# A change to a kernel

A Trainium2 kernel in raw Bass. Each change is traced through the code before it is run; then its result is given, and at the end why.

## The inputs

The reference program's inputs, by name, type and shape:

~~~text
x: float32 [4, 128, 512]
ctx_1024: float32 [4, 2048, 512]
_lenS2: int32 [4]
L0_xattn_Wq: float32 [512, 1024]
L0_xattn_Wk: float32 [512, 1024]
L0_xattn_Wv: float32 [512, 1024]
L0_xattn_Wo: float32 [1024, 512]
L0_xattn_q_norm_w: float32 [64]
L0_xattn_k_norm_w: float32 [64]
L0_attn_w_qkv: float32 [512, 3, 16, 64]
L0_attn_b_qkv: float32 [3, 16, 64]
L0_attn_w_out: float32 [16, 64, 512]
L0_attn_b_out: float32 [512]
L0_ffn_w_gate: float32 [1536, 512]
L0_ffn_w_up: float32 [1536, 512]
L0_ffn_w_down: float32 [512, 1536]
~~~

## The kernel

This version passes the check below. Parts that the changes do not touch are left out, as marked.

~~~python
from contextlib import ExitStack
import concourse.bass as bass
from concourse import mybir
F32 = mybir.dt.float32
F32R = mybir.dt.float32r
F16 = mybir.dt.float16
BF16 = mybir.dt.bfloat16
I32 = mybir.dt.int32
ALU = mybir.AluOpType
ACT = mybir.ActivationFunctionType
AX_X = mybir.AxisListType.X
ABSMAX = bass.bass_isa.ReduceOp.absmax
P = 128
B = 4
D = 512
KD = D // P
S = 2048
HEADS, HD = 16, 64
E = HEADS * HD
# ... lines 20 to 23 left out
CHUNKS = S // CHUNK
UNITS = HALVES * B
GROUPS = HEADS // 2
PROJS = B * GROUPS * CHUNKS
PARTS = 2 * PROJS
SCORE_LAG, EXP_LAG, PV_LAG = 7, 15, 18
# ... lines 30 to 32 left out
W_FIRST, W_EVERY, W_BATCH = 2, 3, PIECES // B
SIDE_COLS = (0, 2, 1, 3, 4, 5)
DRAINED = 8 + 4 * len(SIDE_COLS)
SIDES = DRAINED + 8
S_FIRST, S_EVERY, S_BATCH = 5, 4, 14
X_AT = (-1, 11, 15, 19)
Q_LOAD = 5
BQK_AT = 52
# ... lines 41 to 47 stand in the diff
FF = 1536
KF = FF // P
BLOCK = 32
LN_EPS = 1e-5
RMS_EPS = 1e-5
C_UP, W_UP = 256.0, 8192.0
CW = 1.0 / (C_UP * W_UP)
Q_UP, K_UP, V_UP, P_UP = 32.0, 1024.0, 16.0, 4096.0
W2_UP = 16.0
# ... lines 57 to 65 left out
def program(nc, x, ctx_t, lens, wq, wk, wv, wo, q_norm, k_norm, w_qkv, b_qkv, w_out, b_out,
            w_gate, w_up, w_down, out):
    with ExitStack() as whole:
        of_stage = [None, []]
        def sb(name, shape, dt, ctx=whole):
            return ctx.enter_context(nc.sbuf_tensor(name, shape, dt))
        def sems(ctx, names):
            handles = [nc.alloc_semaphore(n) for n in names.split()]
            if ctx is not of_stage[0]:
                of_stage[:] = [ctx, []]
                def give_back(held=of_stage[1]):
                    nc.clear_and_free_semaphores(held)
                    nc.all_engine_barrier()
                ctx.callback(give_back)
            of_stage[1].extend(handles)
            return handles
        pair = [whole.enter_context(nc.psum_tensor(f"pair{i}", [P, 4, 256], F32)) for i in range(2)]
        bank = [pair[i // 2][:, 2 * (i % 2):2 * (i % 2) + 2, :].rearrange("p a n -> p (a n)") for i in range(4)]
        bank += [whole.enter_context(nc.psum_tensor(f"bank{i}", [P, 512], F32)) for i in range(4, 8)]
# ... lines 85 to 90 left out
        side_kept = nc.dram_tensor("side_kept", [SIDES, P, 2 * D], F16, kind="Internal").ap()
        x_tops, bqk = sb("x_tops", [P, B], F32), sb("bqk", [P, HEADS], F32)
        raws = sb("raws", [P, CTX_RAWS * D], F32)
        ctx_raw = [raws[:, i * D:(i + 1) * D].rearrange("p (k s) -> p k s", k=KD) for i in range(CTX_RAWS)]
        xt = raws[:, :].bitcast(F16).rearrange("p (a k s) -> p a k s", a=2, k=KD)
        arena = sb("arena", [P, 8 * KD * E], F16)
        wkv_hi, wkv_lo = (arena[:, 8192 * i:8192 * (i + 1)].rearrange("p (k g n) -> p k g n", k=KD, g=GROUPS)
                          for i in range(2))
# ... lines 99 to 105 stand in the diff
        side_in = sems(whole, " ".join(f"side_in{i}" for i in range(DRAINED // 4)))
        ot_in = sems(whole, "ot_in0 ot_in1")
        xt_in = sems(whole, " ".join(f"xt_in{i}" for i in range(B)))
        wt_in = sems(whole, " ".join(f"wt_in{i}" for i in range(PIECES // WGROUP)))
# ... lines 110 to 115 stand in the diff
        wd = sb("wd", [P, KF // KD, 2, KD, KD, P], F16)
        feed_forward(nc, sems, sb, bank, locals(), out)
def project(nc, to, x_hi, x_lo, w_hi, w_lo, between=None):
    n = len(x_hi)
    for k in range(n):
        if between:
            between(k)
        nc.tensor.matmul(to, x_hi[k], w_hi[k], start=(k == 0), stop=False)
        nc.tensor.matmul(to, x_hi[k], w_lo[k], start=False, stop=False)
        mm = nc.tensor.matmul(to, x_lo[k], w_hi[k], start=False, stop=(k == n - 1))
    return mm
def cross_attention(nc, sems, sb, bank, g):
    with ExitStack() as c:
        half_neg, wkv_hi, wkv_lo, ctx_raw, ctx_hi, ctx_lo = (
# ... lines 130 to 137 stand in the diff
        q_stack = sb("q_stack", [P, 2, HH, HD], F16, c)
        q_turned = ot[:, 1, 0, :, :].rearrange("p (a h) q -> p a h q", a=2)
        xt0 = [ot[:, 2 + i, :, :, :].rearrange("p a h q -> p (a h q)").rearrange("p (k s) -> p k s", k=KD) for i in range(2)]
# ... lines 141 to 144 left out
        qk_norm = sb("qk_norm", [P, 2, HD], F32, c)
# ... lines 146 to 157 left out
        k_n = sb("k_n", [P, TILES, 2, HD], F32, c)
        k_lh = [sb(f"k_lh{i}", [P, 2, CHUNK], F16, c) for i in range(2)]
        kt = [sb(f"kt{i}", [P, 2 * TILES, P], F16, c) for i in range(KTS)]
        v_hi = [sb(f"v_hi{i}", [P, TILES, 2, VW], F16, c) for i in range(VS)]
        v_lo = [sb(f"v_lo{i}", [P, TILES, 2, VW], F16, c) for i in range(VS)]
        probs = [sb(f"probs{i}", [P, CHUNK], F32, c) for i in range(PROBS)]
        p_parts = [sb(f"p_parts{i}", [P, 2, CHUNK], F16, c) for i in range(PTS)]
# ... lines 165 to 171 stand in the diff
        chunk_max = [sb(f"chunk_max{i}", [P, CHUNKS], F32, c) for i in range(2)]
        head_max = [sb(f"head_max{i}", [P, 1], F32, c) for i in range(2)]
        neg_max = [sb(f"neg_max{i}", [P, 1], F32, c) for i in range(4)]
        NB = D // BLOCK
        q_st = [sb(f"q_now{i}", [P, 2, P], F16, c) for i in range(QS)]
        w_raw = [sb(f"ffn_raw{i}", [P, NB, BLOCK], F32, c) for i in range(2)]
        w_parts = g["row_parts"]
        w_turned = [sb(f"ffn_turned{i}", [P, 2 * KD, P], F16, c) for i in range(2)]
# ... lines 180 to 196 left out
        side_kept_done = sems(c, "side_kept0 side_kept1")
# ... lines 198 to 206 left out
        lens_in, ready, lens_done, left_done, mask_done = sems(c, "lens_in ready lens_done left_done mask_done")
        item_hi_done, item_lo_done, proj_done = sems(c, "item_hi_done item_lo_done proj_done")
        k_sq_done, k_ms_done, k_rinv_done, k_n_done, k_hi_done, k_lo_done = sems(
# ... lines 210 to 212 left out
        v_hi_done, v_lo_done = sems(c, "v_hi_done v_lo_done")
# ... lines 214 to 223 left out
        def part(lag, slot):
            n = slot - lag
            return n if 0 <= n < PARTS else None
# ... lines 227 to 262 left out
        def pair_of_scores(slot):
# ... lines 264 to 266 left out
            return d if 0 < d < PROJS and not odd else None
        def scores_read(slot):
            if slot == SCORE_LAG + 2:
                return [0, 1]
            n = slot - SCORE_LAG - 1
# ... lines 272 to 281 stand in the diff
            b, at = divmod(slot - lag, 2 * CHUNKS * GROUPS)
            j, at = divmod(at - S_FIRST, S_EVERY)
            return S_BATCH * (b - 1) + j if at == 0 and 0 <= j < S_BATCH and 1 <= b < B and S_BATCH * (b - 1) + j < SIDES else None
        def side_rows(j):
            if j < GROUPS:
                return g["wo"][j * P:(j + 1) * P, :]
            if j >= DRAINED:
                return g["w_out"][(j - DRAINED) * P:(j - DRAINED + 1) * P, :]
            n, k = SIDE_COLS[(j - GROUPS) // KD], (j - GROUPS) % KD
            return g["w_qkv"][k * P:(k + 1) * P, n * D:(n + 1) * D]
        def side_home(j):
            if j < GROUPS:
                return wo_at[:, :, j, :]
            n, k = SIDE_COLS[(j - GROUPS) // KD], (j - GROUPS) % KD
            return w_qkv_at[:, :, k, n * D:(n + 1) * D]
        def weight(lag, slot):
            b, at = divmod(slot - lag, 2 * CHUNKS * GROUPS)
            j, at = divmod(at - 2 * W_FIRST - (6 if b == 0 else 0), 2 * W_EVERY)
# ... lines 300 to 306 left out
        def _(sp):
# ... lines 308 to 314 left out
            for i, n in enumerate(("q_norm", "k_norm")):
                sp.dma_start(qk_norm[:, i, :], g[n].partition_broadcast(P)).then_inc(norm_in, 16)
            sp.dma_start(lens_i[:, :], g["lens"].partition_broadcast(P)).then_inc(lens_in, 16)
            for slot in range(-1, LAST):
# ... lines 319 to 344 left out
                if (m := q_unit(5, slot)) is not None:
                    if m == 1:
                        sp.wait_ge(s_done, CHUNKS)
                    if m == 5:
                        sp.wait_ge(q_in[GROUPS // 2 % QS], 16 * (GROUPS // 2 // QS + 1))
# ... lines 350 to 356 left out
                u, at = divmod(slot - Q_LOAD, 8)
# ... lines 358 to 384 left out
                if (j := side(4, slot)) is not None:
                    sp.wait_ge(side_lo_done, j + 1)
                    sp.dma_start(side_kept[j], side_parts[j % 2][:, :, :].rearrange("p a n -> p (a n)")).then_inc(
                        side_kept_done[j % 2], 16)
                if (u := whole_unit(4, slot)) is not None:
                    sp.wait_ge(ol_done, u + 1)
                    sp.dma_start_transpose(ot[:, u // GROUPS, :, u % GROUPS, :],
                                           o_parts[u % 2][:, :, :].rearrange("p a n -> p (a n)")).then_inc(ot_in[u % 2], 16)
                if (b := batch_at(5, slot)) is not None:
                    sp.wait_ge(item_lo_done, len(item_list))
# ... lines 395 to 406 stand in the diff
        @block.gpsimd
        def _(pool):
            nc.gpsimd.memset(half_neg[:, :], -0.5).then_inc(consts, 1)
            nc.gpsimd.memset(k_sq[:, :, :, HD:HD + 1], (K_UP * CW) ** -2 * RMS_EPS).then_inc(consts, 1)
# ... lines 411 to 416 left out
            def x_low(b):
                pool.wait_ge(xh0_done, b + 1)
                nc.gpsimd.tensor_tensor(x_parts[:, 1, :], x_rows[:, :], x_parts[:, 0, :], ALU.subtract).then_inc(xl0_done, 1)
            nc.gpsimd.memset(zeros[:, :], 0.0).then_inc(zero_done, 1)
            nc.gpsimd.iota(key_no[:, :], [[1, CHUNK]], base=0, channel_multiplier=0,
                           allow_small_or_imprecise_dtypes=True).then_inc(ready, 1)
            for i in range(VS):
                nc.gpsimd.memset(v_hi[i][:, :, :, HD:VW], 1.0).then_inc(ready, 1)
                nc.gpsimd.memset(v_lo[i][:, :, :, HD:VW], 0.0).then_inc(ready, 1)
# ... lines 426 to 430 left out
            for t in (ident, ident16):
                nc.gpsimd.affine_select(out=t[:, :], in_=t[:, :], compare_op=ALU.not_equal, fill=1.0, base=0,
                                        pattern=[[-1, P]], channel_multiplier=1).then_inc(consts, 1)
            for slot in range(LAST):
                if slot == BQK_AT + 8:
                    pool.wait_ge(bqk_in[0], 32)
                    nc.gpsimd.tensor_scalar(bqk[:, :], bqk[:, :], W2_UP, None, ALU.mult).then_inc(bqk_in[1], 1)
                if (n := part(EXP_LAG + 1, slot)) is not None:
                    pool.wait_ge(p_hi_done, n + 1)
                    nc.gpsimd.tensor_tensor(p_parts[n % PTS][:, 1, :], probs[n % PROBS][:, :], p_parts[n % PTS][:, 0, :],
                                            ALU.subtract).then_inc(p_lo_done, 1)
                d = slot // 2 - 1
                if slot % 2 == 0 and 0 <= d - 1 < PROJS:
                    pool.wait_ge(k_hi_done, d)
                    nc.gpsimd.tensor_tensor(k_lh[(d - 1) % 2][:, 1, :], k_n[:, :, :, :].rearrange("p t h e -> p (t h e)"),
                                            k_lh[(d - 1) % 2][:, 0, :], ALU.subtract).then_inc(k_lo_done, 1)
                if slot % 2 == 0 and 0 <= d < PROJS:
                    pool.wait_ge(k_ms_done, d + 1)
                    wait(pool, k_n_done, d - 1)
                    nc.gpsimd.tensor_tensor(k_rinv[d % 2][:, :], k_ms[d % 2][:, :], half_neg[:, 0:2 * TILES],
                                            ALU.pow).then_inc(k_rinv_done, 1)
                if (m := q_unit(2, slot)) is not None:
# ... lines 453 to 457 left out
                    nc.gpsimd.tensor_tensor(q_sq, q_rinv[m % 2][:, :].unsqueeze(2).to_broadcast([P, HH, HD]),
                                            norm_w[:, :].unsqueeze(1).to_broadcast([P, HH, HD]), ALU.mult).then_inc(q_rw_done, 1)
# ... lines 460 to 463 left out
                if (j := weight(3, slot)) is not None:
                    pool.wait_ge(w_inv_done, j + 1)
                    pool.wait_ge(w_up_done, j + 1)
                    nc.gpsimd.tensor_tensor(w_raw[j % 2][:, :, :], w_raw[j % 2][:, :, :],
                                            w_inv[:, :].unsqueeze(2).to_broadcast([P, NB, BLOCK]), ALU.mult).then_inc(w_div_done, 1)
                if (j := weight(5, slot)) is not None:
                    pool.wait_ge(w_int_done, j + 1)
                    nc.gpsimd.tensor_tensor(w_raw[j % 2][:, :, :], w_raw[j % 2][:, :, :],
                                            w_up[j % 2][:, :].unsqueeze(2).to_broadcast([P, NB, BLOCK]), ALU.mult).then_inc(w_deq_done, 1)
# ... lines 473 to 486 left out
        def _(act):
            def item_high(item):
# ... lines 489 to 496 left out
                nc.scalar.activation(item_at(0, item), ctx_raw[n % CTX_RAWS], ACT.Copy,
                                     scale=C_UP if kind == "c" else W_UP).then_inc(item_hi_done, 1)
# ... lines 499 to 503 left out
            for slot in range(-1, LAST):
                d = slot // 2 - 1
                if slot % 2 == 0 and 0 <= d < PROJS:
# ... lines 507 to 515 left out
                    nc.scalar.activation(v_hi[d % VS][:, :, :, 0:HD], v_of(d), ACT.Copy,
                                         scale=V_UP * CW).then_inc(v_hi_done, 1)
# ... lines 518 to 527 left out
                if (m := q_unit(1, slot)) is not None:
                    act.wait_ge(qp_done, m + 1)
                    wait(act, q_w_done, m)
                    nc.scalar.activation(q_sq, q_bank[:, :].rearrange("p (h e) -> p h e", h=HH), ACT.Square,
                                         scale=1.0 / W_UP).then_inc(q_sq_done, 1)
                if (m := q_unit(4, slot)) is not None:
                    act.wait_ge(q_w_done, m + 1)
                    wait(act, q_turned_in, 16 * m)
                    nc.scalar.activation(q_stack[:, 0, :, :], q_raw, ACT.Copy).then_inc(q_hi_done, 1)
                if (n := part(EXP_LAG, slot)) is not None:
# ... lines 538 to 542 left out
                    nc.scalar.activation(p_parts[n % PTS][:, 0, :], probs[n % PROBS][:, :], ACT.Copy).then_inc(p_hi_done, 1)
                if slot % 2 == 1 and 0 <= d < PROJS:
                    act.wait_ge(k_n_done, d + 1)
                    wait(act, kt_in[d % 2], 16 * (d // 2))
                    nc.scalar.activation(k_lh[d % 2][:, 0, :], k_n[:, :, :, :].rearrange("p t h e -> p (t h e)"),
                                         ACT.Copy).then_inc(k_hi_done, 1)
                if (j := weight(7, slot)) is not None:
                    act.wait_ge(w_deq_done, j + 1)
                    wait(act, w_turned_in[j % 2], 16 * (j // 2))
                    nc.scalar.activation(w_parts[j % 2][:, 0, :], w_raw[j % 2][:, :, :].rearrange("p a i -> p (a i)"),
                                         ACT.Copy).then_inc(w_hi_done, 1)
                if (j := side(2, slot)) is not None:
# ... lines 555 to 559 left out
                    wait(act, side_kept_done[j % 2], 16 * (j // 2))
                    nc.scalar.activation(side_parts[j % 2][:, 0, :], side_raw[j % 2][:, :], ACT.Copy,
                                         scale=W2_UP).then_inc(side_hi_done, 1)
                if (u := whole_unit(2, slot)) is not None:
                    act.wait_ge(o_done, u + 1)
                    wait(act, ot_in[u % 2], 16 * (u // 2))
                    nc.scalar.activation(o_parts[u % 2][:, 0, :], o_n[u % 2][:, :, :].rearrange("p h e -> p (h e)"),
                                         ACT.Copy).then_inc(oh_done, 1)
                if (b := batch_at(3, slot)) is not None:
                    act.wait_ge(xn_done, b + 1)
                    act.wait_ge(w_turned_in[b], 16 * PIECES // 2)
                    nc.scalar.activation(xn_parts[b % 2][:, 0, :], xn[b % 2], ACT.Copy).then_inc(xh_done, 1)
        @block.vector
        def _(dve):
            def item_low(item):
                n = no[item]
                dve.wait_ge(item_hi_done, n + 1)
                nc.vector.scalar_tensor_tensor(item_at(1, item), ctx_raw[n % CTX_RAWS], C_UP if item[0] == "c" else W_UP,
                                               item_at(0, item), ALU.mult, ALU.subtract).then_inc(item_lo_done, 1)
# ... lines 579 to 583 left out
            def x_normed(b):
                dve.wait_ge(rs0, b + 1)
                wait(dve, xl0_done, b)
                nc.vector.tensor_scalar(x_rows[:, :], resid[:, b, :], mean_var0[:, b, 0:1], rstd0[:, b:b + 1],
                                        ALU.subtract, ALU.mult).then_inc(x0_done, 1)
            def left_of_batches():
                dve.wait_ge(lens_in, 16)
                nc.vector.tensor_copy(lens_f[:, :], lens_i[:, :]).then_inc(lens_done, 1)
                dve.wait_ge(lens_done, 1)
                for k in range(CHUNKS):
                    nc.vector.tensor_scalar(left[:, :, k], lens_f[:, :], float(-CHUNK * k), None, ALU.add).then_inc(left_done, 1)
# ... lines 595 to 601 stand in the diff
                    nc.vector.reciprocal(o_rec[u % 2][:, :], o_new[:, :, HD]).then_inc(rec_done, 1)
                    dve.wait_ge(rec_done, u + 1)
                    wait(dve, ol_done, u - 1)
                    nc.vector.tensor_tensor(o_n[u % 2][:, :, :], o_new[:, :, 0:HD],
                                            o_rec[u % 2][:, :].unsqueeze(2).to_broadcast([P, 2, HD]), ALU.mult).then_inc(o_done, 1)
                for m in scores_read(slot):
                    u, k, h = m // 8, m % 8 // 2, m % 2
                    head, b = 2 * u + h, u // GROUPS
                    if u % GROUPS == 0 and h == 0:
                        if m == 0:
                            dve.wait_ge(ready, 1 + 2 * VS)
                        wait(dve, s_max_done, m)
                        nc.vector.tensor_scalar(mask[:, k, :], key_no[:, :], left[:, b, k:k + 1], NEG, ALU.is_ge,
                                                ALU.mult).then_inc(mask_done, 1)
# ... lines 616 to 621 left out
                    if k == CHUNKS - 1:
# ... lines 623 to 628 left out
                        nc.vector.tensor_scalar(neg_max[head % 4][:, :], head_max[h][:, :], -S_SCALE, LN_P_UP,
                                                ALU.mult, ALU.add).then_inc(neg_max_done, 1)
# ... lines 631 to 636 left out
                if slot % 2 == 1 and 0 <= d < PROJS:
# ... lines 638 to 640 left out
                    nc.vector.tensor_tensor(k_n[:, :, :, :], k_of(d),
                                            k_rinv[d % 2][:, :].rearrange("p (t h) -> p t h", h=2).unsqueeze(3).to_broadcast(
                                                [P, TILES, 2, HD]), ALU.mult).then_inc(k_n_done, 1)
                    nc.vector.scalar_tensor_tensor(v_lo[d % VS][:, :, :, 0:HD], v_of(d), V_UP * CW,
                                                   v_hi[d % VS][:, :, :, 0:HD], ALU.mult, ALU.subtract).then_inc(v_lo_done, 1)
# ... lines 646 to 651 left out
                if slot == 1:
                    dve.wait_ge(norm_in, 32)
                    nc.vector.scalar_tensor_tensor(norm_w[:, :], qk_norm[:, 0, :], Q_UP, qk_norm[:, 1, :], ALU.mult,
                                                   ALU.mult).then_inc(norm_done, 1)
# ... lines 656 to 669 left out
                if (m := q_unit(3, slot)) is not None:
                    dve.wait_ge(q_rw_done, m + 1)
                    wait(dve, q_lo_done, m)
                    nc.vector.tensor_tensor(q_raw, q_bank[:, :].rearrange("p (h e) -> p h e", h=HH), q_sq, ALU.mult).then_inc(q_w_done, 1)
                if (m := q_unit(4, slot)) is not None:
                    dve.wait_ge(q_hi_done, m + 1)
                    nc.vector.tensor_tensor(q_stack[:, 1, :, :], q_raw, q_stack[:, 0, :, :], ALU.subtract).then_inc(q_lo_done, 1)
                if (j := weight(2, slot)) is not None:
# ... lines 678 to 687 left out
                    nc.vector.reciprocal(w_inv[:, :], w_sc[:, :]).then_inc(w_inv_done, 1)
                    wait(dve, w_deq_done, j - 1)
                    nc.vector.tensor_scalar(w_up[j % 2][:, :], w_sc[:, :], W_UP, None, ALU.mult).then_inc(w_up_done, 1)
                if (j := weight(4, slot)) is not None:
                    dve.wait_ge(w_div_done, j + 1)
                    nc.vector.tensor_scalar(w_raw[j % 2][:, :, :], w_raw[j % 2][:, :, :], ROUND, ROUND, ALU.add,
                                            ALU.subtract).then_inc(w_int_done, 1)
                if (j := weight(9, slot)) is not None:
                    dve.wait_ge(w_hi_done, j + 1)
                    nc.vector.tensor_tensor(w_parts[j % 2][:, 1, :], w_raw[j % 2][:, :, :].rearrange("p a i -> p (a i)"),
                                            w_parts[j % 2][:, 0, :], ALU.subtract).then_inc(w_lo_done, 1)
# ... lines 699 to 703 left out
                if (j := side(3, slot)) is not None:
                    dve.wait_ge(side_hi_done, j + 1)
                    nc.vector.scalar_tensor_tensor(side_parts[j % 2][:, 1, :], side_raw[j % 2][:, :], W2_UP,
                                                   side_parts[j % 2][:, 0, :], ALU.mult, ALU.subtract).then_inc(side_lo_done, 1)
                if (b := batch_at(0, slot)) is not None:
                    dve.wait_ge(op_done, b + 1)
                    nc.vector.scalar_tensor_tensor(resid[:, b, :], bank[b][:, :], 1.0 / (V_UP * W2_UP), resid[:, b, :],
                                                   ALU.mult, ALU.add).then_inc(r_done, 1)
# ... lines 712 to 715 left out
                if (b := batch_at(2, slot)) is not None:
                    dve.wait_ge(rs, b + 1)
                    dve.wait_ge(w_lo_done, PIECES)
                    nc.vector.tensor_scalar(xn[b % 2], resid[:, b, :], mean_var[:, b, 0:1], rstd[:, b:b + 1],
                                            ALU.subtract, ALU.mult).then_inc(xn_done, 1)
        @block.tensor
        def _(pe):
            def values(slot):
                if (n := part(PV_LAG, slot)) is not None:
                    u, h, k = n // 8, n % 2, n % 8 // 2
                    at = CHUNKS * u + k
# ... lines 727 to 729 left out
                        pe.wait_ge(pt_copied, n - PE_TURNS + 1)
                    pe.wait_ge(v_lo_done, at + 1)
                    if n % 8 == 0:
# ... lines 733 to 739 stand in the diff
                        nc.tensor.matmul(to, hi, v_hi[at % VS][:, t, h, :], start=False, stop=False)
                        nc.tensor.matmul(to, hi, v_lo[at % VS][:, t, h, :], start=False, stop=False)
                        mm = nc.tensor.matmul(to, lo, v_hi[at % VS][:, t, h, :], start=False,
                                              stop=(n % 8 == 7 and t == TILES - 1))
                    mm.then_inc(pv_done, 1)
            for slot in range(LAST):
                d = slot // 2
                if d < PROJS:
                    b, group = d // CHUNKS // GROUPS, d // CHUNKS % GROUPS
                    if slot % 2 == 0:
                        wait(pe, k_n_done, d - 1)
                        wait(pe, v_lo_done, d - 1)
# ... lines 752 to 759 left out
                    mm.then_inc(proj_done, 1)
# ... lines 761 to 786 left out
                if PARTS + 1 <= slot < OUT_FIRST[0]:
                    pe.wait_ge(k_n_done, PROJS - 1)
                    pe.wait_ge(v_lo_done, PROJS - 1)
# ... lines 790 to 792 left out
                if (n := part(EXP_LAG + 2, slot)) is not None and n >= PE_TURNS:
# ... lines 794 to 797 left out
                    if n == PE_TURNS + 1:
                        pe.wait_ge(k_n_done, PROJS)
                        pe.wait_ge(v_lo_done, PROJS)
# ... lines 801 to 805 left out
                if slot > PARTS:
                    values(slot)
                for b in range(len(OUT_FIRST)):
                    first = (slot - OUT_FIRST[b]) * 2
# ... lines 810 to 817 stand in the diff
                    for k in range(first, first + 2):
                        hi, lo = (ot[:, b, i, k, :] for i in range(2))
                        nc.tensor.matmul(bank[b][:, :], hi, wo_at[:, 0, k, :], start=(k == 0), stop=False)
                        nc.tensor.matmul(bank[b][:, :], hi, wo_at[:, 1, k, :], start=False, stop=False)
                        mm = nc.tensor.matmul(bank[b][:, :], lo, wo_at[:, 0, k, :], start=False, stop=(k == GROUPS - 1))
                    if first + 2 == GROUPS:
                        mm.then_inc(op_done, 1)
def self_attention(nc, sems, sb, bank, g):
    with ExitStack() as c:
        resid, half_neg, x_tops, bqk, ident = (g[n] for n in ("resid", "half_neg", "x_tops", "bqk", "ident"))
# ... lines 828 to 833 stand in the diff
                + [("v", b, n) for b in range(1, 4) for n in range(2)] + [("again", b) for b in range(4)])
        at = {key: n for n, key in enumerate(RING)}
        split_no = {key: sum(k[0] in ("qk", "v") for k in RING[:n + 1]) for n, key in enumerate(RING)}
        EARLY = at["qk", 1, 15] + 1
# ... lines 838 to 840 left out
        qk_hi, qk_lo = (sb(n, [P, HEADS, B * P], F16, c) for n in ("qk_hi", "qk_lo"))
        v_hi, v_lo = (sb(n, [P, B, HEADS, VW], F16, c) for n in ("att_v_hi", "att_v_lo"))
        probs = [sb(f"att_probs{i}", [P, 4, P], F32, c) for i in range(4)]
        p_parts = [sb(f"att_parts{i}", [P, 2, 4 * P], F16, c) for i in range(3)]
        pt = [sb(f"att_pt{i}", [P, 8, P], F16, c) for i in range(TURNED)]
        o_n = [sb(f"att_o_n{i}", [P, 8, HD], F32, c) for i in range(2)]
        o_parts = [sb(f"att_o_parts{i}", [P, 2, D], F16, c) for i in range(2)]
        ots = [ot[:, i, :, :, :] for i in range(B)]
# ... lines 849 to 857 stand in the diff
        stats = sb("att_stats", [P, len(NORMS), 6], F32, c)
        mean_var = sb("att_mean_var", [P, len(NORMS), 2], F32, c)
        rstd, var_eps = (sb(n, [P, len(NORMS)], F32, c) for n in ("att_rstd", "att_var_eps"))
        ring_done, ring_hi, ring_free = sems(c, "ring_done ring_hi ring_free")
# ... lines 862 to 867 stand in the diff
            c, "att_s att_max_done att_neg att_exp att_ph att_pl att_pv")
        rec_done, o_done, oh_done, ol_done = sems(c, "att_rec_done att_o att_oh att_ol")
        stat, agg, v_eps, rs, xn_done, xh_done, xl_done, top_done = sems(
            c, "att_stat att_agg att_v_eps att_rs att_xn_done att_xh att_xl att_top")
        pv = bank_pair(g["pair"][0])
        SCALE = 1.0 / (W2_UP * W2_UP * 8.0)
        block = c.enter_context(nc.Block())
        def bank_of(key):
            return bank[RING_BANKS[at[key]]]
        def score_bank(j):
            return bank[2 + 2 * (j % 2) + j // 2]
# ... lines 879 to 885 stand in the diff
                sp.dma_start_transpose(xt[:, :, :, (2 + m) * P:(3 + m) * P].rearrange("p a k s -> p (a k) s"),
                                       xn_parts[m][:, :, :].rearrange("p a n -> p (a n)")).then_inc(xt_in[2 + m], 16)
# ... lines 888 to 892 left out
            def o_turned(n):
                sp.wait_ge(ol_done, n + 1)
                sp.dma_start_transpose(ots[n // 2][:, n % 2, :, :], o_parts[n % 2][:, :, :].rearrange("p a n -> p (a n)")
                                       ).then_inc(ots_in[n % 2], 16)
# ... lines 897 to 902 stand in the diff
            for j in range(GROUPS):
                sp.dma_start(w_out_at[:, :, j, :], side_kept[32 + j].rearrange("p (a n) -> p a n", a=2)).then_inc(w_out_in[j // 4], 16)
            for n in range(8):
                p_turned(n)
            sp.wait_ge(ring_done, at["qk", 1, 15] + 1)
# ... lines 908 to 915 left out
            sp.wait_ge(ring_done, at["v", 3, 1] + 1)
            weights_turned(range(16, 24))
        @block.gpsimd
# ... lines 919 to 928 stand in the diff
                                    pattern=[[0, 4], [-1, P]], channel_multiplier=1).then_inc(ready, 1)
            def bias_added(b):
# ... lines 931 to 936 left out
            def x_low(m):
                pool.wait_ge(xh_done, m + 1)
                nc.gpsimd.tensor_tensor(xn_parts[m][:, 1, :], xn[m][:, :], xn_parts[m][:, 0, :], ALU.subtract).then_inc(xl_done, 1)
            def p_low(n):
                pool.wait_ge(ph_done, n + 1)
                nc.gpsimd.tensor_tensor(p_parts[n % 3][:, 1, :], probs[n % 4][:, :, :].rearrange("p h k -> p (h k)"),
                                        p_parts[n % 3][:, 0, :], ALU.subtract).then_inc(pl_done, 1)
            def o_low(n):
# ... lines 945 to 950 stand in the diff
            x_low(1)
            pool.wait_ge(b_out_in, 16)
# ... lines 953 to 965 left out
            for m in range(4, 6):
                root(m)
# ... lines 968 to 973 stand in the diff
                if i == 0:
                    for b in (2 * half, 2 * half + 1):
                        pe.wait_ge(xt_in[b], 16)
                cols = i % 2 * E + i // 2 * P
                if half == 0 and i % 8 < 2:
                    pe.wait_ge(side_in[2 + SIDE_COLS.index(cols // D)], 64)
                to, s = placed(("qk", half, i))[:, 0:HALF], slice(half * HALF, (half + 1) * HALF)
                for k in range(KD):
                    w_hi, w_lo = (w[:, a, k, cols:cols + P] for a in range(2))
                    nc.tensor.matmul(to, w_hi, xt[:, 0, k, s], start=(k == 0), stop=False)
                    nc.tensor.matmul(to, w_hi, xt[:, 1, k, s], start=False, stop=False)
                    mm = nc.tensor.matmul(to, w_lo, xt[:, 0, k, s], start=False, stop=(k == KD - 1))
                mm.then_inc(ring_done, 1)
            def values(b, n):
# ... lines 988 to 998 stand in the diff
                    nc.tensor.matmul(to[:, :], x_hi, w[:, 1, k, cols], start=False, stop=False)
                    mm = nc.tensor.matmul(to[:, :], x_lo, w[:, 0, k, cols], start=False, stop=(k == KD - 1))
                mm.then_inc(ring_done, 1)
            def out_projected(key, parts, weights):
                to = placed(key)
                for k in range(GROUPS):
# ... lines 1005 to 1009 left out
            def out(b):
                for i in range(2):
                    pe.wait_ge(ot_in[i], 16 * GROUPS // 2 * (b + 1))
                    pe.wait_ge(side_in[i], 64)
# ... lines 1014 to 1019 left out
            def scored(b):
                pe.wait_ge(ring_free, at["qk", b // 2, 15] + 1)
# ... lines 1022 to 1038 left out
            def valued(n):
                b, j = n // 4, n % 4
                pe.wait_ge(pt_in[n % 3], 16 * (n // 3 + 1))
                if j % 2 == 0:
                    pe.wait_ge(ring_free, max(EARLY, at["v", b, j // 2] + 1))
                    wait(pe, o_done, n // 2)
                for i in range(4):
                    h = 8 * (j // 2) + 2 * i + j % 2
                    hi, lo, to = pt[n % TURNED][:, i, :], pt[n % TURNED][:, 4 + i, :], pv[:, j % 2, i, :]
# ... lines 1048 to 1100 left out
        def _(act):
            def high_qk(half, i):
                key, s = ("qk", half, i), slice(half * HALF, (half + 1) * HALF)
                act.wait_ge(ring_done, at[key] + 1)
                nc.scalar.activation(qk_hi[:, i, s], bank_of(key)[:, 0:HALF], ACT.Identity, bias=bqk[:, i:i + 1]).then_inc(ring_hi, 1)
            def high_v(b, n):
                key = ("v", b, n)
                act.wait_ge(ring_done, at[key] + 1)
                nc.scalar.activation(v_hi[:, b, 8 * n:8 * n + 8, 0:HD], bank_of(key)[:, :].rearrange("p (h e) -> p h e", h=8),
                                     ACT.Copy).then_inc(ring_hi, 1)
            def x_high(m):
                act.wait_ge(xn_done, m + 1)
                act.wait_ge(xt_in[m], 16)
                nc.scalar.activation(xn_parts[m][:, 0, :], xn[m][:, :], ACT.Copy).then_inc(xh_done, 1)
            def powers(n):
# ... lines 1116 to 1122 left out
                nc.scalar.activation(p_parts[n % 3][:, 0, :], probs[n % 4][:, :, :].rearrange("p h k -> p (h k)"),
                                     ACT.Copy).then_inc(ph_done, 1)
            def o_high(n):
                act.wait_ge(o_done, n + 1)
# ... lines 1127 to 1133 stand in the diff
                    x_high(0)
# ... lines 1135 to 1143 stand in the diff
            powers(1)
            for i in range(16):
                high_qk(1, i)
# ... lines 1147 to 1171 left out
        def _(dve):
            def low_qk(half, i):
                key, s = ("qk", half, i), slice(half * HALF, (half + 1) * HALF)
                dve.wait_ge(ring_hi, split_no[key])
                nc.vector.scalar_tensor_tensor(qk_lo[:, i, s], bank_of(key)[:, 0:HALF], bqk[:, i:i + 1], qk_hi[:, i, s], ALU.add,
                                               ALU.subtract).then_inc(ring_free, 1)
            def low_v(b, n):
                key = ("v", b, n)
                dve.wait_ge(ring_hi, split_no[key])
                nc.vector.tensor_tensor(v_lo[:, b, 8 * n:8 * n + 8, 0:HD], bank_of(key)[:, :].rearrange("p (h e) -> p h e", h=8),
                                        v_hi[:, b, 8 * n:8 * n + 8, 0:HD], ALU.subtract).then_inc(ring_free, 1)
            def summed(key):
                b, m = key[1], NORMS.index(key)
                dve.wait_ge(ring_done, at[key] + 1)
# ... lines 1186 to 1189 left out
                dve.wait_ge(ring_free, at[key] + 1)
# ... lines 1191 to 1193 left out
            def normed(key):
                b, m = key[1], NORMS.index(key)
                dve.wait_ge(rs, m + 1)
                to = xn[m][:, :] if key[0] == "out" else xn2[:, b, :]
                if key == ("again", 0):
                    dve.wait_ge(ring_done, at["v", 3, 1] + 1)
                nc.vector.tensor_scalar(to, resid[:, b, :], mean_var[:, m, 0:1], rstd[:, m:m + 1], ALU.subtract,
                                        ALU.mult).then_inc(xn_done, 1)
# ... lines 1202 to 1205 left out
            def maxed(n):
# ... lines 1207 to 1212 left out
                nc.vector.tensor_scalar(neg_max[n % 2][:, :], q_max[n % 2][:, :], -SCALE, LN_P_UP, ALU.mult,
                                        ALU.add).then_inc(neg_done, 1)
            def divided(n):
                dve.wait_ge(pv_done, 2 * n + 2)
                wait(dve, o_done, n - 1)
                nc.vector.reciprocal(rec[n % 2][:, :, :], pv[:, :, :, HD]).then_inc(rec_done, 1)
                dve.wait_ge(rec_done, n + 1)
# ... lines 1220 to 1225 stand in the diff
            nc.vector.bn_stats(stats[:, 0, :], resid[:, 2, :]).then_inc(stat, 1)
            dve.wait_ge(stat, 1)
            nc.vector.bn_aggr(mean_var[:, 0, :], stats[:, 0, :]).then_inc(agg, 1)
            for i in range(16):
                if i == 7:
                    summed(("out", 3))
                low_qk(0, i)
                if i == 1:
                    normed(("out", 2))
# ... lines 1235 to 1242 stand in the diff
            maxed(0)
            maxed(1)
            low_v(0, 1)
# ... lines 1246 to 1283 left out
def feed_forward(nc, sems, sb, bank, g, out):
# ... lines 1285 to 1289 left out
    with ExitStack() as c:
# ... lines 1291 to 1303 left out
        mine, one, tq, scale, inv, raw_inv = (sb(n, [P, 5], F32, c) for n in ("mine", "one", "top_q", "f_scale", "f_inv", "f_raw_inv"))
        y_scale = sb("y_scale", [P, 1], F32, c)
        both = sb("both", [P, 1], F32, c)
        ready, mine_done, tr_done, one_done, spread_done = sems(c, "f_ready mine_done f_tr one_done spread_done")
# ... lines 1308 to 1341 left out
        def _(pe):
# ... lines 1343 to 1377 left out
            for k in range(KF):
                pe.wait_ge(ol_done, k + 1)
                for b in range(B):
                    at = slice(b * P, (b + 1) * P)
# ... lines 1382 to 1388 left out
        def _(act):
            def kept(m):
                act.wait_ge(y_done, m + 1)
                nc.scalar.activation((gate_raw, up_raw)[m // KF][:, m % KF, :], ring[m % 4][:, :], ACT.Copy,
                                     scale=1.0 / W_UP).then_inc(kept_done, 1)
# ... lines 1394 to 1551 left out
~~~

## The check

Each version is built for the chip and then run in the instruction-level simulator with its race detector on. The run must end, and the outputs must be finite and agree with the reference within bounds. A version can fail by a data race, a semaphore race, a deadlock, NaN or inf, wrong values, a read of memory that it has not written, or a refusal by the build. The simulator fills memory that was never written with NaN and refuses most reads of bytes that still belong to an earlier tile. The race detector takes semaphore waits and drains, with what follows from them, as order. Queue order serves between TensorE's matmuls and transposes, except in the row-tile case below; on another engine it does not order a compute instruction's write after an earlier compute instruction's read, whatever the distance. It also counts as data races, when nothing orders them, two engines on one PSUM bank and 32-partition quadrant, reads included; two matmuls from different row tiles of one tiling mode into one bank and quadrant; and two Pool instructions in which different Q7 cores both read or both write the same 16 partitions, the cores being counted from each operand's start partition. A wait on an engine's compute instruction covers its earlier compute instructions. Most reads of SBUF or PSUM bytes last written under another tensor's name are refused, padding included.

## Change 1, to the kernel above

~~~diff
--- before.py
+++ after.py
@@ -41,7 +41,7 @@
 X0_AT = (2, 4, 5)
 Q_AT = {2: (0, 0), 18: (1, 0), 22: (2, 0), 26: (3, 0), 31: (0, 1), 35: (1, 1), 39: (2, 1), 43: (3, 1)}
 Q_UNITS = list(Q_AT.values())
-OUT_FIRST, NORM_AT = (262, 266, 270), (266, 270)
+OUT_FIRST, NORM_AT, WO_FIRST = (258, 262, 266), (262, 266), 249
 MIN_SCALE = 1e-12
 ROUND = 1.5 * 2.0 ** 23
 VW = HD + 1
@@ -99,7 +99,7 @@
         ctx_hi, ctx_lo = (arena[:, 8192 * i:8192 * (i + 1)].rearrange("p (t k s) -> p t k s", t=S // P, k=KD)
                           for i in (2, 3))
         w_qkv_at = arena[:, 0:24576].rearrange("p (a k n) -> p a k n", a=2, k=KD)
-        wo_at = arena[:, 24576:32768].rearrange("p (a k n) -> p a k n", a=2, k=GROUPS)
+        wo_at = arena[:, 24576:32768].rearrange("p (k a n) -> p a k n", a=2, k=GROUPS)
         wt = [w_qkv_at[:, j // 8, j // 2 % 4, j % 2 * E:(j % 2 + 1) * E] if j < 16 else w_qkv_at[:, (j - 16) // 4, j % 4, 2 * E:3 * E]
               for j in range(2 * KF)]
         wt = [t.rearrange("p (a i) -> p a i", i=P) for t in wt]
@@ -110,6 +110,8 @@
         with ExitStack() as attn:
             ot = sb("ot", [P, B, 2, GROUPS, P], F16, attn)
             o_parts = [sb(f"o_parts{i}", [P, 2, P], F16, attn) for i in range(2)]
+            o_rec = [sb(f"o_rec{i}", [P, 2], F32, attn) for i in range(2)]
+            o_n = [sb(f"o_n{i}", [P, 2, HD], F32, attn) for i in range(2)]
             row_parts = [sb(f"row_parts{i}", [P, 2, D], F16, attn) for i in range(2)]
             cross_attention(nc, sems, sb, bank, locals())
             self_attention(nc, sems, sb, bank, locals())
@@ -130,8 +132,7 @@
             g[n] for n in ("half_neg", "wkv_hi", "wkv_lo", "ctx_raw", "ctx_hi", "ctx_lo"))
         resid, ot, xt, wo_at, w_qkv_at, side_kept, side_in, ot_in, xt_in, o_parts, bqk = (
             g[n] for n in ("resid", "ot", "xt", "wo_at", "w_qkv_at", "side_kept", "side_in", "ot_in", "xt_in", "o_parts", "bqk"))
-        o_rec = [sb(f"o_rec{i}", [P, 2], F32, c) for i in range(2)]
-        o_n = [sb(f"o_n{i}", [P, 2, HD], F32, c) for i in range(2)]
+        o_rec, o_n = g["o_rec"], g["o_n"]
         side_raw = [sb(f"side_raw{i}", [P, D], F32, c) for i in range(2)]
         side_parts = [sb(f"side_parts{i}", [P, 2, D], F16, c) for i in range(2)]
         ident, ident16 = g["ident"], g["ident16"]
@@ -165,7 +166,7 @@
         pt = [sb(f"pt{i}", [P, 2 * TILES, P], F16, c) for i in range(PTS)]
         key_no = sb("key_no", [P, CHUNK], F32, c)
         mask = sb("mask", [P, CHUNKS, CHUNK], F32, c)
-        zeros = sb("zeros", [1, 2 * VW], F16, c)
+        zeros = sb("zeros", [P, 2 * VW], F16, c)
         lens_i = sb("lens_i", [P, B], I32, c)
         lens_f = sb("lens_f", [P, B], F32, c)
         left = sb("left", [P, B, CHUNKS], F32, c)
@@ -272,10 +273,10 @@
             return [n] if 2 <= n < PARTS else []
         def head_of(n):
             return 2 * (n // 8) + n % 2
-        LAST = PARTS + PV_LAG + 4
+        LAST = PARTS + PV_LAG
         def whole_unit(lag, slot):
             n = part(PV_LAG + lag, slot)
-            return n // 8 if n is not None and n % 8 == 7 else None
+            return n // 8 if n is not None and n % 8 == 7 and n < PARTS - 1 else None
         def batch_at(lag, slot):
             return NORM_AT.index(slot - lag) if slot - lag in NORM_AT else None
         def side(lag, slot):
@@ -395,12 +396,16 @@
                     sp.wait_ge(xl_done, b + 1)
                     sp.dma_start_transpose(xt[:, :, :, b * P:(b + 1) * P].rearrange("p a k s -> p (a k) s"),
                                            xn_parts[b % 2][:, :, :].rearrange("p a n -> p (a n)")).then_inc(xt_in[b], 16)
+                if 0 <= (j := slot - WO_FIRST) < GROUPS:
+                    if j == 0:
+                        for i in range(2):
+                            sp.wait_ge(side_kept_done[i], 16 * SIDES // 2)
+                    sp.wait_ge(proj_done, PARTS - GROUPS + 1 + j)
+                    sp.dma_start(side_home(j), side_kept[j].rearrange("p (a n) -> p a n", a=2)).then_inc(side_in[j // 4], 16)
                 if slot == PARTS:
                     sp.wait_ge(proj_done, PARTS)
-                    for i in range(2):
-                        sp.wait_ge(side_kept_done[i], 16 * SIDES // 2)
-                for j in range(2 * (slot - PARTS), 2 * (slot - PARTS) + 2):
-                    if 0 <= j < DRAINED:
+                for j in range(GROUPS + 2 * (slot - PARTS), GROUPS + 2 * (slot - PARTS) + 2):
+                    if GROUPS <= j < DRAINED:
                         sp.dma_start(side_home(j), side_kept[j].rearrange("p (a n) -> p a n", a=2)).then_inc(side_in[j // 4], 16)
             for i in range(2):
                 sp.wait_ge(w_kept_done[i], 16 * PIECES // 2)
@@ -595,7 +600,7 @@
                 dve.wait_ge(left_done, CHUNKS)
             for slot in range(-1, LAST):
                 d = slot // 2 - 1
-                if (n := part(PV_LAG + 1, slot)) is not None and n % 8 == 7:
+                if (n := part(PV_LAG + 1, slot)) is not None and n % 8 == 7 and n < PARTS - 1:
                     u = n // 8
                     dve.wait_ge(pv_done, n + 1)
                     wait(dve, o_done, u - 1)
@@ -733,7 +738,7 @@
                         if n == 0:
                             pe.wait_ge(zero_done, 1)
                         wait(pe, o_done, u)
-                        nc.tensor.matmul(bank[7][:, 0:2 * VW], zeros[0:1, 0:P], zeros[0:1, :], start=True, stop=False)
+                        nc.tensor.matmul(bank[7][:, 0:2 * VW], zeros[:, 0:P], zeros[:, :], start=True, stop=False)
                     to = o_new[:, h, :]
                     for t in range(TILES):
                         hi, lo = pt[n % PTS][:, t, :], pt[n % PTS][:, TILES + t, :]
@@ -810,8 +815,8 @@
                     if not 0 <= first < GROUPS:
                         continue
                     if first == 0:
-                        pe.wait_ge(k_n_done, PROJS)
-                        pe.wait_ge(v_lo_done, PROJS)
+                        pe.wait_ge(k_n_done, PROJS - (b < 2))
+                        pe.wait_ge(v_lo_done, PROJS - (b < 2))
                         for i in range(2):
                             pe.wait_ge(ot_in[i], 16 * GROUPS // 2 * (b + 1))
                             pe.wait_ge(side_in[i], 64)
@@ -828,6 +833,8 @@
         xt, ot, w, w_out_at, raws = (g[n] for n in ("xt", "ot", "w_qkv_at", "wo_at", "raws"))
         side_in, side_kept, ot_in, xt_in, wt_in = (g[n] for n in ("side_in", "side_kept", "ot_in", "xt_in", "wt_in"))
         HALF, TURNED = 2 * P, 11
+        last_o, last_rec, last_parts = g["o_n"][1], g["o_rec"][1], g["o_parts"][1]
+        last_new = bank[7][:, 0:2 * VW].rearrange("p (h v) -> p h v", h=2)
         NORMS = [("out", 2), ("out", 3)] + [("again", b) for b in range(B)]
         RING = ([("qk", 0, i) for i in range(7)] + [("out", 3)] + [("qk", 0, i) for i in range(7, 16)]
                 + [("v", 0, n) for n in range(2)] + [("qk", 1, i) for i in range(16)]
@@ -849,9 +856,9 @@
         xn = [sb(f"att_xn{i}", [P, D], F32, c) for i in range(2)]
         xn_parts = g["row_parts"]
         less, beyond = sb("less", [P, P], BF16, c), sb("beyond", [P, 4, P], BF16, c)
-        ones = sb("ones", [P, P], F16, c)
-        bv_row = [t[0:1, :, :].rearrange("p h e -> p (h e)") for t in o_n]
-        bv_hi, bv_lo = (sb(n, [P, E], F16, c) for n in ("bv_hi", "bv_lo"))
+        two_rows = sb("two_rows", [P, P], F16, c)
+        bv_row = [t[:, :, :].rearrange("p h e -> p (h e)") for t in o_n]
+        bv_parts = sb("bv_parts", [P, E], F16, c)
         b_out = sb("b_out_rows", [P, D], F32, c)
         q_max, neg_max = ([sb(f"{n}{i}", [P, 4], F32, c) for i in range(2)] for n in ("att_max", "att_neg_max"))
         rec = [sb(f"att_rec{i}", [P, 2, 4], F32, c) for i in range(2)]
@@ -862,6 +869,7 @@
         bv_in, b_out_in, bv_hi_done, bv_lo_done, ready, zeroed, b_added, r2_done = sems(
             c, "bv_in b_out_in bv_hi_done bv_lo_done att_ready zeroed b_added att_r2_done")
         w_out_in = sems(c, "w_out_in0 w_out_in1")
+        last_rec_done, last_o_done, last_hi_done, last_lo_done = sems(c, "last_rec_done last_o_done last_hi_done last_lo_done")
         pt_in = sems(c, " ".join(f"att_pt_in{i}" for i in range(3)))
         ots_in = sems(c, "ots_in0 ots_in1")
         s_done, max_done, neg_done, exp_done, ph_done, pl_done, pv_done = sems(
@@ -879,7 +887,7 @@
         @block.sync
         def _(sp):
             for i in range(2):
-                sp.dma_start(bv_row[i], g["b_qkv"][2 * E + D * i:2 * E + D * (i + 1)].partition_broadcast(1)).then_inc(bv_in, 16)
+                sp.dma_start(bv_row[i], g["b_qkv"][2 * E + D * i:2 * E + D * (i + 1)].partition_broadcast(P)).then_inc(bv_in, 16)
             sp.dma_start(b_out[:, :], g["b_out"].partition_broadcast(P)).then_inc(b_out_in, 16)
             def x_turned(m):
                 sp.wait_ge(xl_done, m + 1)
@@ -897,6 +905,8 @@
             def weights_turned(js):
                 for j in js:
                     sp.dma_start(g["wt"][j], g["w_kept"][j].rearrange("p (a i) -> p a i", i=P)).then_inc(wt_in[j // WGROUP], 16)
+            sp.wait_ge(last_lo_done, 1)
+            sp.dma_start_transpose(ot[:, B - 1, :, GROUPS - 1, :], last_parts[:, :, :].rearrange("p a n -> p (a n)")).then_inc(ot_in[1], 16)
             x_turned(0)
             x_turned(1)
             sp.wait_ge(ring_done, at["out", 3] + 1)
@@ -919,10 +929,14 @@
         def _(pool):
             nc.gpsimd.memset(less[:, :], 0.0).then_inc(zeroed, 1)
             nc.gpsimd.memset(beyond[:, :, :], 0.0).then_inc(zeroed, 1)
-            nc.gpsimd.memset(ones[:, :], 1.0).then_inc(ready, 1)
+            nc.gpsimd.memset(two_rows[:, :], 0.0).then_inc(zeroed, 1)
             nc.gpsimd.memset(v_hi[:, :, :, HD:VW], 1.0).then_inc(ready, 1)
             nc.gpsimd.memset(v_lo[:, :, :, HD:VW], 0.0).then_inc(ready, 1)
-            pool.wait_ge(zeroed, 2)
+            pool.wait_ge(zeroed, 3)
+            for i in range(2):
+                pool.wait_ge(zeroed, 3 + i)
+                nc.gpsimd.affine_select(out=two_rows[:, :], in_=two_rows[:, :], compare_op=ALU.not_equal, fill=1.0, base=-32 * i,
+                                        pattern=[[0, P]], channel_multiplier=1).then_inc(zeroed, 1)
             nc.gpsimd.affine_select(out=less[:, :], in_=less[:, :], compare_op=ALU.not_equal, fill=-2.0 ** 20, base=0,
                                     pattern=[[-1, P]], channel_multiplier=1).then_inc(ready, 1)
             nc.gpsimd.affine_select(out=beyond[:, :, :], in_=beyond[:, :, :], compare_op=ALU.is_ge, fill=2.0 ** 21, base=0,
@@ -945,6 +959,9 @@
                 pool.wait_ge(oh_done, n + 1)
                 nc.gpsimd.tensor_tensor(o_parts[n % 2][:, 1, :], o_n[n % 2][:, :, :].rearrange("p h e -> p (h e)"),
                                         o_parts[n % 2][:, 0, :], ALU.subtract).then_inc(ol_done, 1)
+            pool.wait_ge(last_hi_done, 1)
+            nc.gpsimd.tensor_tensor(last_parts[:, 1, :], last_o[:, :, :].rearrange("p h e -> p (h e)"), last_parts[:, 0, :],
+                                    ALU.subtract).then_inc(last_lo_done, 1)
             root(0)
             x_low(0)
             root(1)
@@ -968,6 +985,8 @@
         @block.tensor
         def _(pe):
             def placed(key):
+                if at[key] == 1:
+                    pe.wait_ge(last_o_done, 1)
                 wait(pe, ring_free, bank_free[at[key]])
                 return bank_of(key)
             def queries_keys(half, i):
@@ -988,11 +1007,11 @@
                 if b == 0:
                     pe.wait_ge(side_in[2 + SIDE_COLS.index(4 + n)], 64)
                 if b == 0 and n == 0:
-                    pe.wait_ge(ready, 5)
+                    pe.wait_ge(zeroed, 5)
+                    pe.wait_ge(ready, 4)
                     pe.wait_ge(bv_lo_done, 2)
                 to, s, cols = placed(("v", b, n)), slice(b * P, (b + 1) * P), slice(2 * E + n * D, 2 * E + (n + 1) * D)
-                nc.tensor.matmul(to[:, :], ones[0:1, :], bv_hi[0:1, n * D:(n + 1) * D], start=True, stop=False)
-                nc.tensor.matmul(to[:, :], ones[0:1, :], bv_lo[0:1, n * D:(n + 1) * D], start=False, stop=False)
+                nc.tensor.matmul(to[:, :], two_rows[:, :], bv_parts[:, n * D:(n + 1) * D], start=True, stop=False)
                 for k in range(KD):
                     x_hi, x_lo = (xt[:, a, k, s] for a in range(2))
                     nc.tensor.matmul(to[:, :], x_hi, w[:, 0, k, cols], start=False, stop=False)
@@ -1127,7 +1146,9 @@
                 wait(act, ots_in[n % 2], 16 * (n // 2))
                 nc.scalar.activation(o_parts[n % 2][:, 0, :], o_n[n % 2][:, :, :].rearrange("p h e -> p (h e)"),
                                      ACT.Copy).then_inc(oh_done, 1)
-            act.wait_ge(ready, 5)
+            act.wait_ge(last_o_done, 1)
+            act.wait_ge(ot_in[1], 16 * (B * GROUPS // 2 - 1))
+            nc.scalar.activation(last_parts[:, 0, :], last_o[:, :, :].rearrange("p h e -> p (h e)"), ACT.Copy).then_inc(last_hi_done, 1)
             for i in range(16):
                 high_qk(0, i)
                 if i == 1:
@@ -1135,9 +1156,10 @@
                 if i == 4:
                     act.wait_ge(bv_in, 32)
                     for h in range(2):
-                        nc.scalar.activation(bv_hi[0:1, D * h:D * (h + 1)], bv_row[h], ACT.Copy, scale=W2_UP).then_inc(bv_hi_done, 1)
+                        nc.scalar.activation(bv_parts[:, D * h:D * (h + 1)], bv_row[h], ACT.Copy, scale=W2_UP).then_inc(bv_hi_done, 1)
                 if i == 10:
                     x_high(1)
+            act.wait_ge(ready, 4)
             high_v(0, 0)
             powers(0)
             high_v(0, 1)
@@ -1220,6 +1242,10 @@
                 wait(dve, ol_done, n - 1)
                 nc.vector.tensor_tensor(o_n[n % 2][:, :, :].rearrange("p (h a) e -> p a h e", a=2), pv[:, :, :, 0:HD],
                                         rec[n % 2][:, :, :].unsqueeze(3).to_broadcast([P, 2, 4, HD]), ALU.mult).then_inc(o_done, 1)
+            nc.vector.reciprocal(last_rec[:, :], last_new[:, :, HD]).then_inc(last_rec_done, 1)
+            dve.wait_ge(last_rec_done, 1)
+            nc.vector.tensor_tensor(last_o[:, :, :], last_new[:, :, 0:HD], last_rec[:, :].unsqueeze(2).to_broadcast([P, 2, HD]),
+                                    ALU.mult).then_inc(last_o_done, 1)
             nc.vector.scalar_tensor_tensor(resid[:, 2, :], bank[2][:, :], 1.0 / (V_UP * W2_UP), resid[:, 2, :], ALU.mult,
                                            ALU.add).then_inc(r2_done, 1)
             dve.wait_ge(r2_done, 1)
@@ -1235,8 +1261,8 @@
                 if i == 5:
                     for h in range(2):
                         dve.wait_ge(bv_hi_done, h + 1)
-                        nc.vector.scalar_tensor_tensor(bv_lo[0:1, D * h:D * (h + 1)], bv_row[h], W2_UP, bv_hi[0:1, D * h:D * (h + 1)], ALU.mult,
-                                                       ALU.subtract).then_inc(bv_lo_done, 1)
+                        nc.vector.scalar_tensor_tensor(bv_parts[32:64, D * h:D * (h + 1)], bv_row[h][32:64], W2_UP,
+                                                       bv_parts[32:64, D * h:D * (h + 1)], ALU.mult, ALU.subtract).then_inc(bv_lo_done, 1)
                 if i == 8:
                     normed(("out", 3))
             low_v(0, 0)
~~~

### Trace

1. Hunks in order.
 - OUT_FIRST moves to (258, 262, 266), NORM_AT to (262, 266); WO_FIRST = 249 is new.
 - `wo_at` becomes (k a n) in arena 24576:32768.
 - `o_rec` and `o_n` move to the `attn` scope.
 - `zeros` grows from 1 row to P rows, and its matmul to K=128.
 - LAST drops from PARTS+22 to PARTS+18; unit 31 is cut out of `whole_unit` and the DVE division.
 - SP loads wo from slot 249; the w_qkv pieces keep slots from 256.
 - Waits before the first out become PROJS-1 for b<2.
 - Self-attention gains `last_o`, `last_rec`, `last_parts`, `last_new` (bank 7), four semaphores and a `last_o_done` wait in `placed`.
 - `ones`, `bv_hi`, `bv_lo` become `two_rows` and `bv_parts`; `ready` totals 4, `zeroed` 5.

2. Constants. A unit has 8 parts (`u = n // 8`), which with two heads gives CHUNKS = 4. PROJS = 4·8·4 = 128, PARTS = 256, units 0..31, LAST = 274. The last `values` has n = 255 at slot 273, the loop's last slot. Unit 30 (n = 247) runs its lag-4 transpose at slot 269. The latest printed batch lag, 5, gives slot 271. Nothing printed but unit 31 falls off the end.

3. Do the early wo loads overwrite live ctx_lo? ctx_lo is arena 24576:32768 as 16 tiles of KD·P = 512 elements. With (k a n), wo j covers 1024 elements, hence tiles 2j and 2j+1. The last group's projections are d = 124..127, slots 248..255, one `proj_done` per slot. At j = 0 the wait is 256-8+1 = 249, which slot 248 supplies; j = 4 waits 253 from slot 252; j = 7 waits 256 from slot 255. The tile indices of a slot lie in left-out lines; two tiles per slot in rising order match these constants. `sp.wait_ge(proj_done, PARTS - GROUPS + 1 + j)` then closes the write after read.

4. Are the side_kept rows in DRAM by slot 249? SIDES = 40. The last, index 39, is b = 3, j = 11: slot 192+5+44+4 = 245. Both semaphores must reach 16·20 = 320, twenty rows each, and SP issued them four slots earlier. Each `side_in` group of four reaches 64, and PE waits for `side_in[0]` and `[1]` at 64. w_qkv j = 8..31 now takes slots 256..267, after `proj_done` 256. SP at slot 249 waits for PE at slot 248; the printed loads that PE needs there were issued in earlier slots, so no cycle appears.

5. Do the earlier outs hit banks in use? PE waits `k_n_done` d-1 before projection d, so pairs alternate: d = 126 is in pair 0 (banks 0, 1) and d = 127 in pair 1 (banks 2, 3). Outs 0 and 1 need 127 releases of k_n and v_lo, and out 2 needs 128: exactly `PROJS - (b < 2)`. Out 0 fills bank 0 in slots 258..261, and DVE reads it at 262 after `op_done` 1. Out 1 is 262..265, read at 266; out 2 is 266..269 in bank 2.

6. The PE turns run up to slot 272, and their target banks are left out. The old outs occupied banks 0, 1, 2 in slots 262..273, live among the last turns, so turns in fixed banks could not have used those three without destroying sums. The old schedule thus points to other banks, though the choice by n is unseen. The filler before OUT_FIRST shrinks to slot 257. This remains a residual risk with no printed contradiction.

7. Is the normalisation too early? DVE at slot 264 waits `w_lo_done` PIECES and ACT at 265 waits `w_turned_in`. Those waits order the reused rows; only progress could suffer, and the weight schedule does not depend on the outs in any printed line.

8. Unit 31. Nobody in cross-attention waits `pv_done` 256 now. Is bank 7 finished when self-attention's DVE reads it? The `give_back` callback clears the semaphores and calls `nc.all_engine_barrier()`, after the Block is left. The old DVE read bank 2 at the same point, its last matmul being issued in slot 273 with no printed wait. The order therefore rests on the block end and barrier, whose drain is not printed in the kernel; the language describes this barrier as drain plus wait, and drains count as order.

9. The new chain. DVE: reciprocal, wait `last_rec_done` 1, multiply, `last_o_done`. ACT waits that and `ot_in[1]` ≥ 16·15 = 240: the odd units 1..29 are 15 transposes, so the wait is reachable and frees `o_parts[1]`. Pool waits `last_hi_done`; SP waits `last_lo_done` and brings `ot_in[1]` to 256. Out(3) waits 16·4·4 = 256 on both. No arrow goes back to DVE, so there is no cycle. `last_rec` and `last_o` are written whole before they are read.

10. Bank 7 against PE: key 0 goes out without the wait, key 1 waits `last_o_done`, and later keys follow on PE's queue. RING_BANKS is left out. The special case at index 1 fits bank 7 there; if index 0 were bank 7, PE and DVE would collide. Score banks are 2, 4, 3, 5 and pv is 0, 1; 6 and 7 are in neither.

11. `two_rows`: three memsets bring `zeroed` to 3; the selects wait 3 and 4 and bring 5. Their value is p - 32i, so rows 0 and 32 become 1. The waits also separate the Pool accesses. PE waits `zeroed` 5 and `ready` 4 (v_hi, v_lo, less, beyond). The other printed `ready` wait in self-attention is ACT's.

12. `bv_parts`: `bv_row` is broadcast to 128 rows, and ACT writes all rows as hi. DVE, after `bv_hi_done` h+1, rewrites rows 32:64 with lo; all operands start in quadrant 1 and the overlap is identical element for element. PE waits `bv_lo_done` 2. Row 0 gives hi, row 32 gives lo, the others zero times finite: hi + lo. A later write of `att_o_n` follows `pv_done`, which follows that wait.

13. ACT's `ready` wait moved later. `high_v` writes columns 0:HD while the memsets write HD:VW, so nothing earlier needed it.

14. Operands and space: `zeros` is memset whole, and K = 128 puts the zeroing matmul in the same row tiling as the `pt` matmuls. In self-attention `o_n` and `o_rec` add 1040 bytes per partition, while dropping one [P, E] F16 frees 2048. In cross-attention `zeros` already reserved its bytes on every partition.

15. Weighing: no fault is found in the printed lines. The riskiest new access is the DVE read of bank 7, closed against PE's next use by `pe.wait_ge(last_o_done, 1)` if RING_BANKS puts bank 7 at index 1; next comes wo over ctx_lo, closed by the `proj_done` wait. The unseen turn banks leave some doubt of a data race. The forecast is a pass.

Verdict before the run: it passes the check (chance of passing: 76 in 100).

### Result

The version passed the check. It also gave the right result on a Trainium2 chip.

## Why change 1 passed

A near version failed with a data race:

~~~text
RaceCondition: Single-core race (core 0)
WRITE(o_parts1) without proper synchronization with prior op READ(o_parts1) that updates ot_in1 to 240, but this WRITE only waited on ot_in1 >= 224. The prior op is SDMA packets on HWDGE queue of SP (qSPDynamicHW) engines 0,1,2,3,4,5,6,7,8,9,10,11,12,13,14,15 (#755 on engine 0).
Prior Instruction I-1973 :  SP DmaTransposeAnt wait:S[o_low_done]>=30 out=[dt.float16@ot_set+6784:[[8192, 128], [1024, 2], [1, 128]]] in=[dt.float16@o_parts1_set:[[256, 128], [1, 256]]] tile_src_rows=16 tile_src_cols=128  update:S[ot_in1]+=16
[cut]
~~~

From that version to this one:

~~~diff
--- before.py
+++ after.py
@@ -1148,4 +1148,5 @@
                                      ACT.Copy).then_inc(oh_done, 1)
             act.wait_ge(last_o_done, 1)
+            act.wait_ge(ot_in[1], 16 * (B * GROUPS // 2 - 1))
             nc.scalar.activation(last_parts[:, 0, :], last_o[:, :, :].rearrange("p h e -> p (h e)"), ACT.Copy).then_inc(last_hi_done, 1)
             for i in range(16):
~~~

The place where this could most easily have broken is `o_parts[1]`, reused as `last_parts`. Before the change, ACT's unit 31 passed `wait(act, ot_in[u % 2], 16 * (u // 2))`, that is 16·15 = 240. The added `n < PARTS - 1` removes unit 31 from `whole_unit`, and that wait goes with it. What remains is unit 29's wait, 16·14 = 224.

The near version lacks only `act.wait_ge(ot_in[1], 16 * (B * GROUPS // 2 - 1))`, which is 240. Its message names a WRITE to `o_parts1` against the SP transpose that takes `ot_in1` to 240, after a wait of only 224. The prior operation is unit 29: `o_low_done>=30` is u + 1, and offset 6784 = 3·2048 + 5·128 is `ot[:, 3, 0, 5]`. The writer is cut from the message; it is likely ACT's Copy into `last_parts`.

Leaving the first block and its barrier did not order that DMA. The deciding rule, from the message and from the Trainium skill's DMA page, is that a DMA's data is known to be finished at its full semaphore count; a lower count, here 224, does not show it. With the wait, the fifteenth odd transpose has ended before ACT writes. A corrupted transpose on a chip without the wait is not run.

The trace in hindsight. Step 9 decided it: it counted odd units 1..29 as 15 transposes, so 240 "frees `o_parts[1]`", which is what the near version lacks. Step 15 ranked other accesses as riskier.

Step 1 is false: "the w_qkv pieces keep slots from 256". The old loop `2 * (slot - PARTS)` reached j = 8 at slot 260 and j = 31 at 271; now they take 256..267, as step 4 says.

Steps 3 and 5 inferred tile and pair order from left-out lines, step 6 the turn banks, step 10 RING_BANKS; step 8 relied on an unprinted block end. The pass settles those doubts for the race detector in the version run.

To carry over. When the last trip of a loop is moved into a later block, list the waits that trip made and check that each buffer it reuses that an SP DMA may still be reading is still held back by the DMA's full semaphore count; here leaving the block and its barrier did not order a DMA still reading the buffer.
